# A change to a kernel

A Trainium2 kernel in raw Bass. Each change is traced through the code before it is run; then its result is given, and at the end why.

## The inputs

The reference program's inputs, by name, type and shape:

~~~text
x: float32 [4, 512, 512]
fside_BxS2xS2_0: float32 [4, 512, 512]
ctx_1024: float32 [4, 512, 256]
L0_attn_q_weight: float32 [512, 512]
L0_attn_k_weight: float32 [512, 512]
L0_attn_v_weight: float32 [512, 512]
L0_attn_o_weight: float32 [512, 512]
L0_attn_q_bias: float32 [512]
L0_attn_k_bias: float32 [512]
L0_attn_v_bias: float32 [512]
L0_attn_o_bias: float32 [512]
L0_ffn_router_w: float32 [8, 512]
L0_ffn_w1: float32 [2048, 512]
L0_ffn_b1: float32 [2048]
L0_ffn_w2: float32 [512, 2048]
L0_ffn_b2: float32 [512]
~~~

## The kernel

This version passes the check below. Parts that the changes do not touch are left out, as marked.

~~~python
from contextlib import ExitStack
import concourse.bass as bass
from concourse import mybir
F32, BF16, F16, U32 = mybir.dt.float32, mybir.dt.bfloat16, mybir.dt.float16, mybir.dt.uint32
ALU, ACT, AX = mybir.AluOpType, mybir.ActivationFunctionType, mybir.AxisListType
RMAX = bass.bass_isa.ReduceOp.max
P = 128
B, S, D = 4, 512, 512
T = B * S
NT = T // P
CT = D // P
HEADS, DH = 32, 16
# ... lines 13 to 19 left out
ROUND = 12582912.0
# ... lines 21 to 27 left out
FT = FF // P
FFH = D // 2
EPS = 1e-6
Q8 = 127.0
RING = 4
# ... lines 33 to 39 left out
class Own:
    def __init__(self, eng, sem):
        self.eng, self.sem, self.n = eng, sem, 0
    def __call__(self, ins):
        self.n += 1
        ins.then_inc(self.sem, 1)
        self.eng.wait_ge(self.sem, self.n)
def decoder_kernel(nc, x, fside, ctxw, wq, wk, wv, wo, wt, brows, router, w1, b1, w2, b2, out):
    ctx = ExitStack()
    with ctx:
        def sb(name, shape, dt=F32):
            return ctx.enter_context(nc.sbuf_tensor(name, shape, dt))
        def sem(name):
            return ctx.enter_context(nc.semaphore(name))
# ... lines 54 to 59 stand in the diff
        QTF = slab[2][:, 0:4096].bitcast(BF16)
        XF = [slab[3][:, 1024 * n:1024 * n + 1024] for n in range(1, 4)]
        SPLIT = slab[3][:, 4096:7168].bitcast(F16).rearrange("p (r s t) -> p r s t", r=3, s=2)
        WT3 = slab[3][:, 0:6144].rearrange("p (m i o) -> p m i o", m=3, i=CT)
        WR = slab[4][:, 0:4096].rearrange("p (r o d) -> p r o d", r=2, o=CT)
        WI = slab[4][:, 4096:6144].bitcast(BF16).rearrange("p (r o d) -> p r o d", r=2, o=CT)
        WTMP = slab[4][:, 6144:8192].rearrange("p (o d) -> p o d", o=CT)
        V = slab[4][:, :].rearrange("p (b g k c) -> p b g k c", b=B, g=NG, k=KB)
        DGI = slab[2][:, 5120:7168].rearrange("p (m d) -> p m d", d=D)
        DGS = slab[2][:, 4096:5120].rearrange("p (m d) -> p m d", d=D)
        SWI = slab[3][:, 6144:7680].rearrange("p (m d) -> p m d", d=D)
        CBP = slab[3][:, 0:768].bitcast(BF16).rearrange("p (m d) -> p m d", d=D)
# ... lines 72 to 77 left out
        CTX = slab[1][:, :].rearrange("p (g q) -> p g q", q=S)
        H2 = slab[1][:, :].rearrange("p (t d) -> p t d", d=D)
        DIN = (D, FFH)
        def tiles(n, lo, width, dt=F32):
            a = slab[n][:, lo:lo + (width * 4 if dt == F32 else width * 2)]
            a = a if dt == F32 else a.bitcast(dt)
            return a.rearrange("p (t d) -> p t d", t=4)
# ... lines 85 to 90 stand in the diff
            return (n // 2) % 2
        def batch(n):
            return 2 * (n % 2) + n // 4
        def width(n):
            return DIN[layer(n)]
        OWN_SLAB = (2, 4)
        LW = [[tiles(3, 4096 * c + 2048 * a, DIN[a]) for a in range(2)] for c in range(2)]
        LA = [tiles(3, 4096 * c + 3072, FFH) for c in range(2)]
        LXQ = [[tiles(m, 0, w, BF16) for w in DIN] for m in OWN_SLAB]
# ... lines 100 to 109 stand in the diff
        WRAW2 = slab[1][:, :].rearrange("p (o f) -> p o f", o=CT)
        def halves(ap, n):
            return ap.bitcast(F16).rearrange("p (s n f) -> p s n f", s=2, n=n)
        W1T, W2T = halves(slab[3][:, :], CT), halves(slab[4][:, :], FT)
        XG = slab[2][:, 0:4096].rearrange("p (t d) -> p t d", d=D)
        XGT = halves(slab[2][:, 4096:8192], CT)
        HID = [halves(slab[n][:, :], FT) for n in range(2)]
        SPREAD = slab[4][:, 0:DH * P]
# ... lines 118 to 124 stand in the diff
        identf, ones = sb("identf", [P, P]), sb("ones", [P, P])
        identb = sb("identb", [P, P], BF16)
        LWM = [HB[:, 0], HB[:, 1]]
        CXS = HB[:, 0:2]
        VST = HB[:, 2:4].rearrange("p r (k h c) -> p r k h c", k=KB, h=GH)
        stats = sb("stats", [P, NT, 6])
        mv = sb("mv", [P, NT, 2])
        ve, rstd, half = sb("ve", [P, NT]), sb("rstd", [P, NT]), sb("half", [P, NT])
        sw, swi, wamax = sb("sw", [P, 4, CT]), sb("swi", [P, 4, CT]), sb("wamax", [P, CT])
        brow = sb("brow", [4, D])
        hot = sb("hot", [P, S], BF16)
        PARTS = 3 * NC // B
        COMB, GROUP = HB[0:8, 0, 0:64].bitcast(BF16), HB[0:4, 0, 128:256]
        small = {n: sb(n, [P, CT * NC]) for n in ("mx", "mn", "cbias", "cmax", "ind", "pw", "inv", "pws", "sc")}
        tm, tmaxb, s0, s0i = sb("tm", [P, NC]), sb("tmaxb", [P, NC]), sb("s0", [P, NC]), sb("s0i", [P, NC])
        s0col = sb("s0col", [P, NT])
        AQ = sb("AQ", [P, 2, CT, NC])
# ... lines 142 to 145 left out
        MT = SWV[0:32, 0:128].bitcast(F16).rearrange("p (a q) -> p a q", a=2)
        rnd = sb("rnd", [P, 4])
        below = rnd[:, 2:4]
        bound, bounds, qk_scale = sb("bound", [P, 4]), sb("bounds", [P, 4]), sb("qk_scale", [P, 4])
        lr, ls, lsi = sb("lr", [P, CT]), sb("ls", [P, CT]), sb("lsi", [P, CT])
        roots = small["mx"][:, 2 * CT:4 * CT].rearrange("p (a i) -> p a i", a=2)
# ... lines 152 to 158 stand in the diff
            for d in shape:
                n *= d
            words = n if dt != BF16 else n // 2
            a = wbf[:, at[0]:at[0] + words]
            at[0] += words
# ... lines 164 to 186 left out
        RWRAW = route(D)
        LGT = route(S)
        assert at[0] <= 4096
        b1col = sb("b1col", [P, FT])
# ... lines 191 to 199 left out
        PS = ctx.enter_context(nc.psum_tensor("PS", [P, 8, 512], F32))
# ... lines 201 to 208 left out
        def bc(ap):
            return ap.unsqueeze(2).broadcast_to([P, ap.shape[1], CHUNK])
# ... lines 211 to 220 left out
        x_in = [sem(f"x_in{b}") for b in range(B)]
        w_in = [sem(f"w_in{m}") for m in range(4)]
        b_in, wt_in, dgi_ready, hot_ready, swi_ready, swi_out = (
            sem(n) for n in ("b_in", "wt_in", "dgi_ready", "hot_ready", "swi_ready", "swi_out"))
        hot_mm, dgo_ready = sem("hot_mm"), sem("dgo_ready")
        dve_own, pool_own = sem("dve_own"), sem("pool_own")
        consts = sem("consts")
        sw_ready, w_scaled, wi_ready, wb_tr, wb_out = (
            sem(n) for n in ("sw_ready", "w_scaled", "wi_ready", "wb_tr", "wb_out"))
        ve_ready, rstd_ready, rows_ready, rows_tr, rows_out = (
            sem(n) for n in ("ve_ready", "rstd_ready", "rows_ready", "rows_tr", "rows_out"))
        tm_ready, tmax_ready, qs_ready, q_dve, q_act, q_step = (
            sem(n) for n in ("tm_ready", "tmax_ready", "qs_ready", "q_dve", "q_act", "q_step"))
        cbt_ready, dg_ready, swrow_ready, cb_ready, cbp_ready, ab_ready = (
            sem(n) for n in ("cbt_ready", "dg_ready", "swrow_ready", "cb_ready", "cbp_ready", "ab_ready"))
        qk_mm, qk_scaled, qk_h, qk_l = (sem(n) for n in ("qk_mm", "qk_scaled", "qk_h", "qk_l"))
        bound_ready, bounds_ready, scale_ready, kp_ready, identh_ready = (
            sem(n) for n in ("bound_ready", "bounds_ready", "scale_ready", "kp_ready", "identh_ready"))
        split_out = [sem(f"split_out{r}") for r in range(3)]
        v_mm, v_scaled = sem("v_mm"), sem("v_scaled")
        qk_in = [sem(f"qk_in{r}") for r in range(RING)]
        s_ready, s_free, ms_ready, mt_ready, mt_copied = (
            sem(n) for n in ("s_ready", "s_free", "ms_ready", "mt_ready", "mt_copied"))
        mrow_in = [sem("mrow_in0"), sem("mrow_in1")]
        st_ready, probs, vst_ready, pv_done, cx_copied = (
            sem(n) for n in ("st_ready", "probs", "vst_ready", "pv_done", "cx_copied"))
        cx_out = [sem("cx_out0"), sem("cx_out1")]
        den_in = [sem("den_in0"), sem("den_in1")]
        rd_ready, rb_mm = sem("rd_ready"), sem("rb_mm")
# ... lines 250 to 259 stand in the diff
            sem(n) for n in ("lgt_ready", "logit_tr", "wt_tr", "wt_out", "rwt_ready", "logit_mm", "lg_ready", "lg_exp"))
        oh_ready, cum_ready, any_ready, rank_ready, dest_ready, meta_out, meta_in = (
            sem(n) for n in ("oh_ready", "cum_ready", "any_ready", "rank_ready", "dest_ready", "meta_out", "meta_in"))
        sid_ready, xg_zero = sem("sid_ready"), sem("xg_zero")
        xg_in = [sem(f"xg_in{t}") for t in range(ST)]
        sq_ready, b1_ready, f_mm, f_sum, f_top, f_scales, wt_lo, x_lo, gelu_done, hid_lo = (
            sem(n) for n in ("sq_ready", "b1_ready", "f_mm", "f_sum", "f_top", "f_scales", "wt_lo", "x_lo", "gelu_done", "hid_lo"))
        f1_mm, gelu_out, f2_mm, y_ready, y_out = (sem(n) for n in ("f1_mm", "gelu_out", "f2_mm", "y_ready", "y_out"))
# ... lines 268 to 279 left out
        SBANKS = (0, 2)
# ... lines 281 to 303 left out
        def _(sp):
            weights = (wq, wk, wv, wo)
            def load_w(m):
                sp.dma_start(WR[:, m % 2], weights[m].rearrange("(o p) d -> p o d", p=P)).then_inc(w_in[m], 16)
            def load_x(b):
                sp.dma_start(X[:, 4 * b:4 * b + 4], x[b].rearrange("(t p) d -> p t d", p=P)).then_inc(x_in[b], 16)
# ... lines 310 to 321 left out
            def load_qk(i, r):
                for a in range(2):
                    for m, dst in enumerate((QP, KP)):
                        src = QKS[m][:, bass.ds(i, 1), DH * a:DH * a + DH].rearrange("s i j h q -> j (s i) (h q)")
                        sp.dma_start(dst[LOW * a:LOW * a + MROW, r].rearrange("p h q -> p (h q)"),
# ... lines 327 to 352 left out
            def send_context(i, r):
                sp.wait_ge(cx_copied, i + 1)
                g = (i - r % 2) // 2 if isinstance(i, int) else (i - r % 2) * S
                for h in range(GH):
                    p0 = 64 * (r % 2) + DH * h
                    dst = CTX[p0:p0 + DH, g] if isinstance(i, int) else slab[1][p0:p0 + DH, bass.ds((i - r % 2) * (S // 2), S)]
                    sp.dma_start(dst, CXS[32 * h:32 * h + DH, r % 2]).then_inc(cx_out[r % 2], 16)
# ... lines 360 to 374 left out
                sp.wait_ge(c, 5 * 16 * (NI // 2))
            sp.dma_start(DENS[ROWS_A:P], DEN[ROWS_A:P]).then_inc(den_in[1], 16)
            sp.wait_ge(pv_done, KB * NI)
            for n in range(LSTEPS):
                if n >= 4:
# ... lines 380 to 385 stand in the diff
            sp.wait_ge(x2_done, 3)
            sp.dma_start(WRAW1, w1.rearrange("(j p) d -> p j d", p=P)).then_inc(w1_in, 16)
            for k, b in enumerate((0, 2, 1, 3)):
                sp.wait_ge(x2_done, k + 1)
                sp.dma_start(out[b].rearrange("(t p) d -> p t d", p=P), X[:, 4 * b:4 * b + 4]).then_inc(x2_out, 16)
# ... lines 391 to 398 left out
        def _(pool):
            own = Own(pool, pool_own)
            own(nc.gpsimd.memset(identf[:, :], 0.0))
            nc.gpsimd.affine_select(out=identf[:, :], in_=identf[:, :], compare_op=ALU.not_equal, fill=1.0, base=0,
                                    pattern=[[-1, P]], channel_multiplier=1).then_inc(consts, 1)
            own(nc.gpsimd.memset(half[:, :], -0.5))
            nc.gpsimd.memset(ones[:, :], 1.0).then_inc(consts, 1)
            own(nc.gpsimd.memset(rnd[:, 0:1], ROUND))
            nc.gpsimd.memset(rnd[:, 1:2], -ROUND).then_inc(consts, 1)
            def diagonal(dst, scale, signal):
                nc.gpsimd.tensor_tensor(dst.rearrange("p (o q) -> p o q", q=P),
                                        identf[:, :].unsqueeze(1).broadcast_to([P, CT, P]),
                                        scale.unsqueeze(2).broadcast_to([P, CT, P]), ALU.mult).then_inc(signal, 1)
# ... lines 412 to 419 left out
            def inv_std(lo, hi, k):
                pool.wait_ge(ve_ready, k)
                r, v, h = (by_chain(a[:, :])[:, :, lo:hi] for a in (rstd, ve, half))
# ... lines 423 to 440 left out
            def body(i, r):
# ... lines 442 to 446 left out
                if isinstance(i, int) and i in (EARLY, EARLY + 1):
                    n = 64 * (i - EARLY)
                    nc.gpsimd.tensor_copy(SPREAD.rearrange("p (r j) -> p r j", j=DH)[:, n:n + 64],
                                          identf[:, n:n + 64].unsqueeze(2).broadcast_to([P, 64, DH])).then_inc(consts, 1)
            steps(pool, body)
            pool.wait_ge(rb_mm, B * CT)
            diagonal(DGO, swi[:, 3], dgo_ready)
            quantise(2)
            inv_std(0, 1, 2)
            own(nc.gpsimd.memset(ls[:, :], 0.5))
            def root(n):
# ... lines 458 to 477 stand in the diff
            own(nc.gpsimd.memset(onesb[:, :], 1.0))
            own(nc.gpsimd.iota(sid, pattern=[[0, ST]], base=T, channel_multiplier=0))
            own(nc.gpsimd.tensor_copy(SMETA[:, :, 0], sid))
            nc.gpsimd.memset(SMETA[:, :, 1:4], 0.0).then_inc(sid_ready, 1)
            own(nc.gpsimd.iota(dest, pattern=[[P, NT]], base=0, channel_multiplier=1))
# ... lines 483 to 507 left out
        def _(dve):
            own = Own(dve, dve_own)
            dve.wait_ge(consts, 1)
            own(nc.vector.tensor_copy(identb[:, :], identf[:, :]))
            def weight(m):
                dve.wait_ge(w_in[m], 16)
                own(nc.vector.tensor_reduce(wamax[:, :], WR[:, m % 2], AX.X, ALU.max, apply_absolute_value=True))
                own(nc.vector.tensor_scalar(sw[:, m], wamax[:, :], 1.0 / QMAX, 1e-9, ALU.mult, ALU.max))
                nc.vector.reciprocal(swi[:, m], sw[:, m]).then_inc(sw_ready, 1)
            def statistics(lo, hi):
                for t in range(lo, hi):
                    ins = nc.vector.bn_stats(stats[:, t], X[:, t])
                own(ins)
            def moments(lo, hi):
                for t in range(NT):
                    if lo <= t // KB % 2 < hi:
                        ins = nc.vector.bn_aggr(mv[:, t], stats[:, t])
                own(ins)
                nc.vector.tensor_scalar(by_chain(ve[:, :])[:, :, lo:hi], by_chain(mv[:, :, 1])[:, :, lo:hi], LN_EPS, None,
                                        ALU.add).then_inc(ve_ready, 1)
            def norm(k):
# ... lines 529 to 531 left out
                for t in range(NT):
                    if t >= 4:
                        dve.wait_ge(rows_tr, NT * (k - 1) + t - 3)
                    nc.vector.tensor_scalar(HB[:, t % 4], X[:, t], mv[:, t, 0:1], rstd[:, t:t + 1],
                                            ALU.subtract, ALU.mult).then_inc(rows_ready, 1)
            def extremes(b):
                lo, hi = b * BCN // B, (b + 1) * BCN // B
                _, v = quantised(lo, hi)
                nc.vector.tensor_reduce(small["mx"][:, lo:hi], v, AX.X, ALU.max)
                own(nc.vector.tensor_reduce(small["mn"][:, lo:hi], v, AX.X, ALU.min))
            def bound_of_scores():
                dve.wait_ge(b_in, 16)
                own(nc.vector.memset(bound[:, :], 0.0))
                own(nc.vector.tensor_reduce(bound[:, 0:2], sw[:, 0:2], AX.X, ALU.max))
                own(nc.vector.tensor_reduce(qk_scale[0:4, 0:1], brow[:, :], AX.X, ALU.max, apply_absolute_value=True))
                nc.vector.tensor_scalar(bound[0:4, 2:4], identf[0:4, 0:2], qk_scale[0:4, 0:1], None,
                                        ALU.mult).then_inc(bound_ready, 1)
            def scales_of_scores():
                dve.wait_ge(bounds_ready, 1)
                own(nc.vector.scalar_tensor_tensor(bounds[:, 0:2], bounds[:, 0:2], QK_BOUND, bounds[:, 2:4], ALU.mult, ALU.add))
                nc.vector.scalar_tensor_tensor(qk_scale[:, 2:3], bounds[:, 0:1], QK_TOP ** -2.0, bounds[:, 1:2], ALU.mult,
                                               ALU.mult).then_inc(scale_ready, 1)
                own(nc.vector.reciprocal(bounds[:, 2:4], bounds[:, 0:2]))
                own(nc.vector.tensor_scalar(qk_scale[:, 0:2], bounds[:, 2:4], QK_TOP, None, ALU.mult))
            def chunk_bias_parts(k, ps, scale, part, first=0):
                y = CBY[:, first:first + part.shape[1]]
                dve.wait_ge(cb_ready, k)
                own(nc.vector.tensor_tensor(y, ps, scale, ALU.mult))
                for g in range(2):
                    own(nc.vector.tensor_copy(part, y))
                    ins = nc.vector.scalar_tensor_tensor(part if g else y, part, below[:, g:g + 1], y, ALU.mult, ALU.add)
# ... lines 563 to 565 left out
            def quantise(k, bias_parts):
                s = small
                flat = {n: s[n][:, :] for n in s}
                own(nc.vector.tensor_tensor(flat["sc"], flat["mx"], flat["mn"], ALU.add))
                own(nc.vector.tensor_scalar(flat["cbias"], flat["sc"], 0.5, None, ALU.mult))
                own(nc.vector.tensor_tensor(flat["mx"], flat["mx"], flat["cbias"], ALU.subtract))
                own(nc.vector.tensor_tensor(flat["mn"], flat["cbias"], flat["mn"], ALU.subtract))
                own(nc.vector.tensor_tensor(flat["cmax"], flat["mx"], flat["mn"], ALU.max))
                nc.vector.tensor_reduce(tm[:, :].rearrange("p (b n) -> p b n", b=B),
                                        s["cmax"][:, :].rearrange("p (b c n) -> p b n c", b=B, c=CT), AX.X,
# ... lines 576 to 580 left out
                def each_tile(ap):
                    return ap[:, :].rearrange("p (b n) -> p b n", b=B).unsqueeze(2).broadcast_to([P, B, CT, NC // B])
# ... lines 583 to 585 left out
                def passes(j, dst):
                    return nc.vector.scalar_tensor_tensor(flat[dst], flat["cmax"], 2.0 ** (7 - j), flat["mx"],
                                                          ALU.mult, ALU.is_gt)
                own(passes(0, "ind"))
                for j in range(7):
# ... lines 591 to 593 left out
                    own(nc.vector.scalar_tensor_tensor(flat["pw"], flat[now], 1.0, flat["pw"], ALU.add, ALU.mult))
# ... lines 595 to 597 left out
                own(nc.vector.reciprocal(flat["inv"], flat["sc"]))
                own(nc.vector.tensor_scalar(s0[:, :], s0[:, :], 1e-9, None, ALU.max))
                own(nc.vector.reciprocal(s0i[:, :], s0[:, :]))
                own(nc.vector.tensor_tensor(flat["mn"].rearrange("p (c b n) -> p c b n", b=B, c=CT), over_channels(s["cbias"]),
                                            s0i[:, :].rearrange("p (b n) -> p b n", b=B).unsqueeze(1).broadcast_to(
                                                [P, CT, B, NC // B]), ALU.mult))
                nc.vector.tensor_copy(CBX[k - 1].rearrange("p c (b g n) -> p (c b) g n", b=B, g=4),
                                      flat["mn"].rearrange("p (c n) -> p c n", n=NC // B).unsqueeze(2).broadcast_to(
                                          [P, CT * B, 4, NC // B]))
                for n, m in enumerate(((0, 1, 2), (3,))[k - 1]):
                    ins = nc.vector.tensor_scalar(pick[n].rearrange("p (b g n) -> p b g n", b=B, g=4),
                                                  s0i[0:4, :].rearrange("p (b n) -> p b n", b=B).unsqueeze(2).broadcast_to(
                                                      [4, B, 4, NC // B]), identf[0:4, m:m + 1], None, ALU.mult)
# ... lines 611 to 614 left out
                for lo, hi in ((0, Q_HALF), (Q_HALF, Q_DVE)):
                    part, v = quantised(lo, hi)
                    own(nc.vector.tensor_tensor(v, v, bc(s["cbias"][:, lo:hi]), ALU.subtract))
                    own(nc.vector.tensor_tensor(v, v, bc(s["inv"][:, lo:hi]), ALU.mult))
                    own(nc.vector.tensor_scalar(part, part, ROUND, ROUND, ALU.add, ALU.subtract))
# ... lines 620 to 627 left out
            own(nc.vector.tensor_copy(COMB.rearrange("p (t j) -> p t j", j=8), identb[0:8, 0:8].unsqueeze(1).broadcast_to([8, 16, 8])))
            own(nc.vector.tensor_copy(GROUP.rearrange("p (b g j) -> p b g j", b=4, g=4),
                                      identf[0:4, 0:4].unsqueeze(1).unsqueeze(3).broadcast_to([4, 4, 4, 8])))
# ... lines 631 to 650 left out
            for m in range(2):
                ins = nc.vector.tensor_tensor(AQ[:, m], s0[:, :].unsqueeze(1).broadcast_to([P, CT, NC]),
                                              sw[:, m].unsqueeze(2).broadcast_to([P, CT, NC]), ALU.mult)
# ... lines 654 to 657 left out
            def rest(u):
                dve.wait_ge(qk_h, u + 1)
                nc.vector.tensor_tensor(SPLIT[:, u % 3, 1], XF[u % 3], SPLIT[:, u % 3, 0], ALU.subtract).then_inc(qk_l, 1)
# ... lines 661 to 676 left out
            nc.vector.tensor_copy(identh, identf[:, :]).then_inc(identh_ready, 1)
            def maxima(i, r):
                for j, ahead, x, n in pairs(i):
                    ring, bank = (r + ahead) % RING, SBANKS[x % 2]
                    dve.wait_ge(s_ready, 8 * j + x + 1)
                    nc.vector.tensor_reduce(NM[:, ring].rearrange("p (a x) -> p a x", a=2)[:, :, x], PS[:, bank:bank + 2, :], AX.X,
                                            ALU.max, negate=True).then_inc(s_free, 1)
                    if x == 7:
# ... lines 685 to 689 left out
                        nc.vector.scalar_tensor_tensor(MS_PARTS[:, 1], nm, 1.0 / ROW_UNIT, MS_PARTS[:, 0], ALU.mult,
                                                       ALU.subtract).then_inc(ms_ready, 1)
# ... lines 692 to 702 left out
            for n in range(B * CT):
                if n == 0:
                    dve.wait_ge(den_in[0], 16)
                    nc.vector.reciprocal(RECIP[0:ROWS_A], DENS[0:ROWS_A]).then_inc(rd_ready, 1)
                if n == 2 * CT:
                    dve.wait_ge(den_in[1], 16)
                    nc.vector.reciprocal(RECIP[ROWS_A:P], DENS[ROWS_A:P]).then_inc(rd_ready, 1)
# ... lines 710 to 714 left out
            def bias_parts():
                dve.wait_ge(swi_out, 4)
                chunk_bias_parts(2, PS[:, 7:8], SWIO.unsqueeze(1), CBPO.unsqueeze(1))
            quantise(2, bias_parts)
            def residual(t):
                dve.wait_ge(o_scaled, t + 1)
                nc.vector.tensor_tensor(X[:, t], X[:, t], HB[:, t % 4], ALU.add).then_inc(x1_done, 1)
# ... lines 722 to 730 left out
            residual(NT - 1)
            dve.wait_ge(x1_done, NT)
            for b in (0, 2):
                statistics(KB * b, KB * b + KB)
            moments(0, 1)
# ... lines 736 to 749 stand in the diff
                if n < 2:
                    b = 2 * n + 1
                    statistics(KB * b, KB * b + KB)
                if n == 0:
                    second_norm(1)
# ... lines 755 to 757 left out
                    second_norm(n + 2)
                if n in (4, 5):
                    finish(n - 2)
                if n == 5:
                    moments(0, 1)
# ... lines 763 to 770 stand in the diff
                own(nc.vector.tensor_scalar(lmax[:, :, 0:ic], lmax[:, :, 0:ic], EPS, None, ALU.max))
                own(nc.vector.reciprocal(lr[:, 0:ic], lmax[:, 1, 0:ic]))
                nc.vector.tensor_tensor(lr[:, 0:ic], lr[:, 0:ic], lmax[:, 0, 0:ic], ALU.mult).then_inc(l_ratio, 1)
# ... lines 774 to 784 stand in the diff
                nc.vector.tensor_tensor(wi, wi, PS[:, 4 * c + 3:4 * c + 4, 0:w].broadcast_to([P, 4, w]),
                                        ALU.mult).then_inc(l_xs, 1)
            def steps_of_rounding(n):
                c, xi, wi = chain(n), xin(n), LW[chain(n)][layer(n)]
                dve.wait_ge(l_xs, n + 1)
                nc.vector.tensor_reduce(lmax[:, 0], xi, AX.X, ALU.max, apply_absolute_value=True)
# ... lines 791 to 801 stand in the diff
                for t in range(4):
                    dve.wait_ge(l_mm, 4 * n + t + 1)
                    nc.vector.scalar_tensor_tensor(LH[c][:, t], PS[:, 4 * c + (2, 3, 0, 1)[t]], lsc[c][:, 0, t:t + 1],
                                                   ROWW[c], ALU.mult, ALU.mult).then_inc(l_h, 1)
            def finish(n):
                c = chain(n)
                if layer(n) == 0:
                    dve.wait_ge(l_silu, 2 * (n // 4) + c + 1)
                    own(nc.vector.tensor_tensor(LA[c], LH[c][:, :, 0:FFH], LH[c][:, :, FFH:D], ALU.mult))
                else:
                    b = batch(n)
                    dve.wait_ge(l_h, 4 * n + 4)
                    nc.vector.tensor_tensor(X[:, 4 * b:4 * b + 4], X[:, 4 * b:4 * b + 4], LH[c], ALU.add
# ... lines 815 to 819 left out
            for n in range(LSTEPS):
# ... lines 821 to 826 left out
            product(LSTEPS - 1)
            finish(LSTEPS - 1)
# ... lines 829 to 831 left out
            nc.vector.tensor_reduce(fsum[:, 1:2], b1col[:, :], AX.X, ALU.max, apply_absolute_value=True).then_inc(b1_ready, 1)
# ... lines 833 to 840 left out
            own(nc.vector.tensor_reduce(mxl, LG, AX.X, ALU.max))
            nc.vector.tensor_tensor(LG, LG, mxl.unsqueeze(2).broadcast_to([P, NT, E]), ALU.subtract).then_inc(lg_ready, 1)
            dve.wait_ge(lg_exp, 1)
            own(nc.vector.tensor_reduce(mxl, PR, AX.X, ALU.add))
            own(nc.vector.reciprocal(wgt, mxl))
            own(nc.vector.tensor_tensor(PR, PR, wgt.unsqueeze(2).broadcast_to([P, NT, E]), ALU.mult))
# ... lines 847 to 854 left out
            own(nc.vector.tensor_tensor(OH, iota8.unsqueeze(1).broadcast_to([P, 2 * NT, E]),
                                        idxf.rearrange("p k t -> p (k t)").unsqueeze(2).broadcast_to([P, 2 * NT, E]),
                                        ALU.is_equal))
            nc.vector.tensor_copy(OHB, OH).then_inc(oh_ready, 1)
            def prefix(total, a, b, count):
                src, step = total, 1
                while step < count:
                    dst = a if src is not a else b
                    own(nc.vector.tensor_copy(dst[:, 0:step], src[:, 0:step]))
                    own(nc.vector.tensor_tensor(dst[:, step:count], src[:, step:count], src[:, 0:count - step], ALU.add))
                    src, step = dst, 2 * step
# ... lines 866 to 869 left out
            own(nc.vector.tensor_tensor(TOT, at_end, TOT, ALU.subtract))
            own(nc.vector.tensor_tensor(CUMB, PS[:, 2, 0:2 * NT * E].rearrange("p (t e) -> p t e", e=E), TOT, ALU.add))
            own(nc.vector.tensor_tensor(CUMA, CUMB, OH, ALU.mult))
            own(nc.vector.tensor_reduce(cnt, CUMA, AX.X, ALU.add))
# ... lines 874 to 878 left out
            own(nc.vector.tensor_tensor(META[:, :, 1], cnt[:, 0:NT], cnt[:, NT:2 * NT], ALU.add))
            own(nc.vector.tensor_copy(META[:, :, 2], mv[:, :, 0]))
            own(nc.vector.tensor_copy(META[:, :, 3], rstd[:, :]))
# ... lines 882 to 884 left out
            own(nc.vector.tensor_tensor(wgt, at_end, wgt, ALU.subtract))
            own(nc.vector.tensor_tensor(mxl, PS[:, 4, 0:NT], wgt, ALU.add))
            own(nc.vector.scalar_tensor_tensor(mxl, mxl, -1.0 - 2 * SLOTS, anyk, ALU.add, ALU.mult))
            nc.vector.tensor_scalar(dest, mxl, float(2 * SLOTS), None, ALU.add).then_inc(dest_ready, 1)
            def low(n):
# ... lines 890 to 893 left out
                nc.vector.scalar_tensor_tensor(part[:, 1], ps, fw[:, n // FT:n // FT + 1], part[:, 0], ALU.mult,
                                               ALU.subtract).then_inc(wt_lo, 1)
# ... lines 896 to 900 left out
            own(nc.vector.reciprocal(fbound[:, 0:1], froot[:, 0:1]))
            own(nc.vector.tensor_scalar(fback1, fbound[:, 0:1], 1.0 / W_TOP, None, ALU.mult))
            own(nc.vector.scalar_tensor_tensor(fbound[:, 1:2], fbound[:, 0:1], X_NORM, ftop[:, 1:2], ALU.mult, ALU.add))
            own(nc.vector.reciprocal(fhid, fbound[:, 1:2]))
# ... lines 905 to 914 left out
            own(nc.vector.reciprocal(fback2, froot[:, 1:2]))
# ... lines 916 to 923 left out
            def low_rows(t):
                dve.wait_ge(rows_out, 2 * NT + t + 1)
                nc.vector.tensor_tensor(XGT[:, 1, :, P * t:P * t + P], PS[:, 6 + t % 2].rearrange("p (c q) -> p c q", c=CT),
                                        XGT[:, 0, :, P * t:P * t + P], ALU.subtract).then_inc(x_lo, 1)
            for t in range(ST):
                dve.wait_ge(xg_in[t], 16)
                dve.wait_ge(rows_tr, 2 * NT + t - 3)
                nc.vector.tensor_scalar(HB[:, t % 4], XG[:, t], SMETA[:, t, 2:3], SMETA[:, t, 3:4],
                                        ALU.subtract, ALU.mult).then_inc(rows_ready, 1)
# ... lines 933 to 935 left out
            for n in range(2 * FT):
                h, j = n // FT, n % FT
                dve.wait_ge(gelu_out, n + 1)
                nc.vector.scalar_tensor_tensor(HID[h][:, 1, j], HB[:, n % 4], fhid, HID[h][:, 0, j], ALU.mult,
                                               ALU.subtract).then_inc(hid_lo, 1)
            for t in range(ST):
                dve.wait_ge(f2_mm, t + 1)
                own(nc.vector.scalar_tensor_tensor(YR[:, t % 2], PS[:, 4 + t % 2], fback2, b2row, ALU.mult, ALU.add))
                nc.vector.scalar_tensor_tensor(XG[:, t], YR[:, t % 2], SMETA[:, t, 1:2], XG[:, t], ALU.mult,
                                               ALU.add).then_inc(y_ready, 1)
        @block.tensor
        def _(pe):
# ... lines 948 to 984 left out
            for m in range(3):
                pe.wait_ge(dgi_ready, m + 1)
                nc.tensor.matmul(PS[:, m, :], ones[:, :], DGI[:, m], start=True, stop=True).then_inc(swi_ready, 1)
            pe.wait_ge(dg_ready, 2)
            for n in range(2):
                nc.tensor.matmul(PS[:, 4 + n, :], ones[:, :], DGS[:, n], start=True, stop=True).then_inc(swrow_ready, 1)
# ... lines 991 to 1006 left out
            for u in range(NT):
# ... lines 1008 to 1013 left out
                for q in range(2):
                    for i in range(CT):
                        nc.tensor.matmul(PS[:, qk_banks(u) + q, :], WB[:, m, i, P * o:P * o + P], QT[:, 2 * half + q, i],
# ... lines 1017 to 1026 left out
                for i in range(CT):
                    nc.tensor.matmul(PS[:, 6 + u % 2, :], QT[:, u // 4, i, P * (u % 4):P * (u % 4) + P], WB[:, 2, i],
# ... lines 1029 to 1036 left out
            def scores(i, r, lo, hi):
                for j, ahead, x, n in pairs(i, lo, hi):
                    ring, bank = (r + ahead) % RING, SBANKS[x % 2]
# ... lines 1040 to 1043 left out
                    for a in range(2):
                        rows = slice(LOW * a, LOW * a + MROW)
                        ins = nc.tensor.matmul(PS[:, bank + a, :], QP[rows, ring, p, P * t:P * t + P], KP[rows, ring, p, :],
# ... lines 1047 to 1121 left out
            nc.tensor.matmul(PS[:, 6, :], ones[:, :], DGO, start=True, stop=True).then_inc(swi_ready, 1)
            chunk_bias(2, 3, (7,))
            pe.wait_ge(q_dve, 3)
            for t in range(NT):
# ... lines 1126 to 1130 left out
                for i in range(CT):
                    nc.tensor.matmul(PS[:, t % 4, :], QT[:, t // 4, i, P * (t % 4):P * (t % 4) + P], WB[:, 3, i], start=i == 0,
# ... lines 1133 to 1139 left out
            def turn_maxima(n):
                c = chain(n)
                if n >= 2:
                    pe.wait_ge(l_h, 4 * (n - 1))
                for a, m, ready in ((1, LWM[c], l_wmax), (0, LXM[c], l_max)):
                    pe.wait_ge(ready, n + 1)
# ... lines 1146 to 1157 stand in the diff
                pe.wait_ge((l_xq, l_wq)[k], n + 1)
                if k:
                    pe.wait_ge(l_out, 3 * n + 1)
                for i in range(width(n) // P):
                    for t in range(4):
                        ins = nc.tensor.transpose(ps[:, S * i + P * t:S * i + P * t + P],
                                                  (LXQ, LWQ)[k][c][layer(n)][:, t, P * i:P * i + P], identb[:, :])
                ins.then_inc(l_qt, 1)
            turn_maxima(0)
# ... lines 1167 to 1174 stand in the diff
                if more:
                    spread_roots(n + 1)
                turn(n, 1)
                pe.wait_ge(l_out, 3 * n + 3)
                for t in range(4):
                    for i in range(ic):
                        ins = nc.tensor.matmul(PS[:, 4 * c + (2, 3, 0, 1)[t]], LXT[c][layer(n)][:, i, P * t:P * t + P],
                                               LWT[c][layer(n)][:, i], start=i == 0, stop=i == ic - 1)
                    ins.then_inc(l_mm, 1)
            pe.wait_ge(l_h, 8 * B)
            norm(2)
            pe.wait_ge(rw_in, 16)
            for i in range(CT):
                ins = nc.tensor.transpose(PS[:, 0, E * i:E * i + E], RWRAW[0:E, P * i:P * i + P], identf[0:E, 0:E])
# ... lines 1189 to 1197 left out
            for q in range(KB):
                ins = nc.tensor.transpose(PS[:, 0, P * q:P * q + P], LGT[:, P * q:P * q + P], identf[:, :])
# ... lines 1200 to 1209 left out
            for k, (lo, hi) in enumerate(((0, 2), (2, 3))):
                pe.wait_ge(sq_ready, k + 1)
                nc.tensor.matmul(PS[:, 3 - k, 256 + lo:256 + hi], ones[:, :], fsum[:, lo:hi], start=True, stop=True).then_inc(f_mm, 1)
            for n in range(2 * FT):
# ... lines 1214 to 1217 left out
                for i in range(CT):
                    raw = WRAW1[:, n, P * i:P * i + P] if n < FT else WRAW2[:, i, P * (n - FT):P * (n - FT) + P]
                    ins = nc.tensor.transpose(PS[:, WBANK[n % 4], P * i:P * i + P], raw, identf[:, :])
# ... lines 1221 to 1248 left out
        def _(act):
            def weight(m):
                act.wait_ge(wb_tr, m + 1)
                nc.scalar.activation(WB[:, m], WTRB, ACT.Copy).then_inc(wb_out, 1)
            def norm(k, dst=HT, count=NT):
                for t in range(count):
                    n = NT * (k - 1) + t
                    act.wait_ge(rows_tr, n + 1)
                    nc.scalar.activation(HT[:, t // 4, :, P * (t % 4):P * (t % 4) + P] if dst is HT
                                         else dst[:, 0, :, P * t:P * t + P], PS[:, 8 - norm_banks(k) + t % norm_banks(k)].rearrange(
                                             "p (c q) -> p c q", c=CT), ACT.Copy).then_inc(rows_out, 1)
            def round_weight(m):
# ... lines 1261 to 1263 left out
                for o in range(CT):
                    nc.scalar.activation(WTMP[:, o], WR[:, m % 2, o], ACT.Identity, bias=rnd[:, 0:1],
                                         scale=swi[:, m, o:o + 1]).then_inc(w_scaled, 1)
# ... lines 1267 to 1269 left out
                nc.scalar.activation(WI[:, m % 2], WTMP[:, :, :], ACT.Identity, bias=rnd[:, 1:2]).then_inc(wi_ready, 1)
            def quantise(k):
# ... lines 1272 to 1274 left out
                for bias, scale in ((small["ind"], None), (None, small["inv"])):
                    for q in range(lo, hi):
                        part, _ = quantised(q, q + 1)
                        nc.scalar.activation(part, part, ACT.Identity, bias=bias[:, q:q + 1] if bias else rnd[:, 0:1],
                                             scale=scale[:, q:q + 1] if scale else 1.0).then_inc(q_step, 1)
                    count_q[0] += hi - lo
                    act.wait_ge(q_step, count_q[0])
                nc.scalar.activation(a, a, ACT.Identity, bias=rnd[:, 1:2]).then_inc(q_step, 1)
                count_q[0] += 1
                act.wait_ge(q_step, count_q[0])
                for q in range(lo, hi):
                    part, _ = quantised(q, q + 1)
                    ins = nc.scalar.activation(QTF[:, CHUNK * q:CHUNK * q + CHUNK], part, ACT.Copy,
                                               scale=small["pws"][:, q:q + 1])
# ... lines 1289 to 1302 left out
            for n, row in enumerate((SWV, SWO)):
                act.wait_ge(swrow_ready, n + 1)
                nc.scalar.activation(row[:, :], PS[:, 4 + n], ACT.Copy).then_inc(swi_out, 1)
# ... lines 1306 to 1321 left out
            def body(i, r):
                for t in range(16):
# ... lines 1324 to 1327 left out
                    nc.scalar.activation(PROB[:, k, 2 * a + p], PS[:, st_bank(t), :], ACT.Exp,
                                         scale=score_scale).then_inc(probs, 1)
# ... lines 1330 to 1332 left out
            copy_context(NI - 1, RING - 1)
            act.wait_ge(swi_ready, 4)
            nc.scalar.activation(SWIO, PS[:, 6, :], ACT.Copy).then_inc(swi_out, 1)
            quantise(2)
            def silu(n):
# ... lines 1338 to 1346 stand in the diff
                act.wait_ge(l_scaled, 4 * n + 4)
                nc.scalar.activation(LWQ[c][a], LW[c][a], ACT.Identity, bias=rnd[:, 1:2]).then_inc(l_wq, 1)
                if n and layer(n - 1) == 0:
                    silu(n - 1)
                act.wait_ge(l_rowt, n + 1)
                nc.scalar.activation(ROWW[c], PS[:, 4 * c], ACT.Copy).then_inc(l_out, 1)
                for k, dst in enumerate((LXT, LWT)):
                    ps = PS[:, 4 * c + 2 * (1 - k):4 * c + 2 * (1 - k) + 2].rearrange("p a b -> p (a b)").bitcast(BF16)
                    act.wait_ge(l_qt, 2 * n + k + 1)
                    nc.scalar.activation(dst[c][a], ps[:, 0:4 * width(n)].rearrange("p (i t) -> p i t", t=S),
                                         ACT.Copy).then_inc(l_out, 1)
            norm(2)
            act.wait_ge(l_h, 8 * B)
# ... lines 1360 to 1367 left out
            for n in range(2 * FT):
# ... lines 1369 to 1372 left out
                if n < FT:
                    dst, ps = W1T[:, 0, :, P * n:P * n + P], ps.rearrange("p (c q) -> p c q", c=CT)
                else:
                    dst = W2T[:, 0, n - FT]
                nc.scalar.activation(dst, ps, ACT.Copy, scale=fw[:, n // FT:n // FT + 1]).then_inc(wt_out, 1)
# ... lines 1378 to 1380 left out
            for n in range(2 * FT):
# ... lines 1382 to 1385 left out
                nc.scalar.activation(HB[:, n % 4], PS[:, n % 4], ACT.Gelu, bias=b1col[:, j:j + 1],
                                     scale=fback1).then_inc(gelu_done, 1)
                act.wait_ge(gelu_done, n + 1)
                nc.scalar.activation(HID[h][:, 0, j], HB[:, n % 4], ACT.Copy, scale=fhid).then_inc(gelu_out, 1)
# ... lines 1390 to 1415 left out
~~~

## The check

Each version is built for the chip and then run in the instruction-level simulator with its race detector on. The run must end, and the outputs must be finite and agree with the reference within bounds. A version can fail by a data race, a semaphore race, a deadlock, NaN or inf, wrong values, a read of memory that it has not written, or a refusal by the build. The simulator fills memory that was never written with NaN and refuses most reads of bytes that still belong to an earlier tile.

## Change 1, to the kernel above

~~~diff
--- before.py
+++ after.py
@@ -54,6 +54,7 @@
         def dram(name, shape, dt=F32):
             return nc.dram_tensor(name, shape, dt, kind="Internal").ap()
         slab = [sb(f"slab{i}", [P, 8192]) for i in range(5)]
+        WB = sb("WB", [P, 4, CT, D], BF16)
         X = slab[0][:, :].rearrange("p (t d) -> p t d", d=D)
         HT = slab[1][:, :].rearrange("p (b c t) -> p b c t", b=B, c=CT)
         QT = slab[2][:, 0:4096].bitcast(BF16).rearrange("p (b c t) -> p b c t", b=B, c=CT)
@@ -85,6 +86,7 @@
         def turned(n, lo, w):
             return slab[n][:, lo:lo + w * 2].bitcast(BF16).rearrange("p (i t) -> p i t", i=w // P)
         LSTEPS = 2 * B
+        wbf = WB[:, :, :, :].rearrange("p a b c -> p (a b c)").bitcast(F32)
         def chain(n):
             return n % 2
         def layer(n):
@@ -100,10 +102,12 @@
         LWQ = [[tiles(m, 1024, w, BF16) for w in DIN] for m in OWN_SLAB]
         LXT = [[turned(m, 2048, w) for w in DIN] for m in OWN_SLAB]
         LWT = [[turned(m, 3072, w) for w in DIN] for m in OWN_SLAB]
-        LXM = [slab[m][:, 2048:2560] for m in OWN_SLAB]
+        LXM = [slab[m][:, 6144:6656] for m in OWN_SLAB]
         LH = [tiles(m, 4096, D) for m in OWN_SLAB]
-        DIAG = [slab[m][:, 6144:7680].rearrange("p (a d) -> p a d", a=3) for m in OWN_SLAB]
         ROWW = [slab[m][:, 7680:8192] for m in OWN_SLAB]
+        ABSX, ABSW = (wide.rearrange("p (t d) -> p t d", t=4) for wide in (wbf[:, 0:2048], wbf[:, 2048:4096]))
+        def absolute(where, n):
+            return where[:, :, 0:width(n)]
         def xin(n):
             return H2[:, 4 * batch(n):4 * batch(n) + 4] if layer(n) == 0 else LA[chain(n)]
         WRAW1 = slab[2][:, :].rearrange("p (j d) -> p j d", d=D)
@@ -118,7 +122,6 @@
         DENS, RECIP = slab[4][:, 2048:2560], slab[4][:, 2560:3072]
         EARLY = NI - RING
         ROWS_A = (B - 1) * NG * GH
-        WB = sb("WB", [P, 4, CT, D], BF16)
         WOT = sb("WOT", [P, CT, D])
         HB = sb("HB", [P, 4, D])
         SWV, SWO = sb("SWV", [P, D]), sb("SWO", [P, D])
@@ -152,7 +155,6 @@
         lmax = small["mx"][:, 0:2 * CT].rearrange("p (a i) -> p a i", a=2)
         lsc = [small["sc"][:, 2 * CT * c:2 * CT * (c + 1)].rearrange("p (a i) -> p a i", a=2) for c in range(2)]
         lin = [small["inv"][:, 2 * CT * c:2 * CT * (c + 1)].rearrange("p (a i) -> p a i", a=2) for c in range(2)]
-        wbf = WB[:, :, :, :].rearrange("p a b c -> p (a b c)").bitcast(F32)
         at = [0]
         def route(*shape, dt=F32):
             n = 1
@@ -250,10 +252,10 @@
         norm_done = sem("norm_done")
         o_mm, o_scaled, x1_done = (sem(n) for n in ("o_mm", "o_scaled", "x1_done"))
         lw_in = [sem(f"lw_in{n}") for n in range(4)]
-        l_max, l_maxt, l_ratio, l_root, l_diag, l_row, l_xs, l_scale, l_scaled, l_xq, l_wq, l_qt, l_rowt, l_out = (
-            sem("l_" + n) for n in ("max", "maxt", "ratio", "root", "diag", "row", "xs", "scale", "scaled", "xq", "wq", "qt",
+        l_xabs, l_wabs, l_h2, l_max, l_maxt, l_ratio, l_root, l_roots, l_row, l_xs, l_scale, l_xscaled, l_scaled, l_xq, l_wq, l_qt, l_rowt, l_out = (
+            sem("l_" + n) for n in ("xabs", "wabs", "h2", "max", "maxt", "ratio", "root", "roots", "row", "xs", "scale", "xscaled", "scaled", "xq", "wq", "qt",
                                     "rowt", "out"))
-        l_wmax, l_mm, l_h, l_silu, l_diagw = sem("l_wmax"), sem("l_mm"), sem("l_h"), sem("l_silu"), sem("l_diagw")
+        l_wmax, l_mm, l_h, l_silu = sem("l_wmax"), sem("l_mm"), sem("l_h"), sem("l_silu")
         x2_done, x2_out, w1_in, w2_in, b12_in, rw_in, meta_init = (
             sem(n) for n in ("x2_done", "x2_out", "w1_in", "w2_in", "b12_in", "rw_in", "meta_init"))
         lgt_ready, logit_tr, wt_tr, wt_out, rwt_ready, logit_mm, lg_ready, lg_exp = (
@@ -380,6 +382,7 @@
                     sp.wait_ge(l_wq, n - 3)
                 src = (fside, ctxw)[layer(n)][batch(n)]
                 sp.dma_start(LW[chain(n)][layer(n)], src.rearrange("(o p) d -> p o d", p=P)).then_inc(lw_in[n % 4], 16)
+            sp.wait_ge(l_wmax, LSTEPS)
             sp.dma_start(RWRAW[0:E], router).then_inc(rw_in, 16)
             sp.dma_start(b1col[:, :], b1.rearrange("(j p) -> p j", p=P), allow_slow_non_contiguous=True).then_inc(b12_in, 16)
             sp.dma_start(b2row, b2.unsqueeze(0).broadcast_to([P, D])).then_inc(b12_in, 16)
@@ -458,20 +461,15 @@
                 w = width(n) // P
                 pool.wait_ge(l_ratio, n + 1)
                 nc.gpsimd.tensor_tensor(lsi[:, 0:w], lr[:, 0:w], ls[:, 0:w], ALU.pow).then_inc(l_root, 1)
-            def weight_diagonal(n):
-                c = chain(n)
-                pool.wait_ge(l_scale, n + 1)
-                nc.gpsimd.tensor_tensor(DIAG[c][:, 2].rearrange("p (o q) -> p o q", q=P),
-                                        identf[:, :].unsqueeze(1).broadcast_to([P, CT, P]),
-                                        lsc[c][:, 1].unsqueeze(2).broadcast_to([P, CT, P]), ALU.mult).then_inc(l_diagw, 1)
             for n in range(LSTEPS):
                 root(n)
                 if n == 1:
                     inv_std(1, 2, 3)
                 if n == 5:
                     inv_std(0, 1, 4)
-                weight_diagonal(n)
             inv_std(1, 2, 5)
+            pool.wait_ge(l_max, LSTEPS)
+            pool.wait_ge(l_wmax, LSTEPS)
             own(nc.gpsimd.memset(tri[:, :], 1.0))
             own(nc.gpsimd.affine_select(out=tri[:, :], in_=tri[:, :], compare_op=ALU.is_ge, fill=0.0, base=0,
                                         pattern=[[1, P]], channel_multiplier=-1))
@@ -736,14 +734,14 @@
             def second_norm(n):
                 dve.wait_ge(rstd_ready, 2 + n // 4)
                 for t in range(4 * batch(n), 4 * batch(n) + 4):
-                    ins = nc.vector.tensor_scalar(H2[:, t], X[:, t], mv[:, t, 0:1], rstd[:, t:t + 1], ALU.subtract,
-                                                  ALU.mult)
-                own(ins)
+                    nc.vector.tensor_scalar(H2[:, t], X[:, t], mv[:, t, 0:1], rstd[:, t:t + 1], ALU.subtract,
+                                            ALU.mult).then_inc(l_h2, 1)
+            def largest_of_tiles(dst, a, signal):
+                own(nc.vector.tensor_tensor(a[:, 0:2], a[:, 0:2], a[:, 2:4], ALU.max))
+                nc.vector.tensor_tensor(dst, a[:, 0], a[:, 1], ALU.max).then_inc(signal, 1)
             def weight_maxima(n):
-                dve.wait_ge(lw_in[n % 4], 16 * (n // 4 + 1))
-                nc.vector.tensor_reduce(LWM[chain(n)][:, 0:width(n)],
-                                        LW[chain(n)][layer(n)].rearrange("p t d -> p d t"), AX.X, ALU.max,
-                                        apply_absolute_value=True).then_inc(l_wmax, 1)
+                dve.wait_ge(l_wabs, n + 1)
+                largest_of_tiles(LWM[chain(n)][:, 0:width(n)], absolute(ABSW, n), l_wmax)
             def meanwhile(n):
                 if n + 1 < LSTEPS:
                     weight_maxima(n + 1)
@@ -763,8 +761,12 @@
             def scales(n):
                 c, w, xi, wi = chain(n), width(n), xin(n), LW[chain(n)][layer(n)]
                 ic = w // P
-                nc.vector.tensor_reduce(LXM[c][:, 0:w], xi.rearrange("p t d -> p d t"), AX.X, ALU.max,
-                                        apply_absolute_value=True).then_inc(l_max, 1)
+                if layer(n) == 0:
+                    dve.wait_ge(l_xabs, 2 * (n // 4) + c + 1)
+                    largest_of_tiles(LXM[c][:, 0:w], absolute(ABSX, n), l_max)
+                else:
+                    nc.vector.tensor_reduce(LXM[c][:, 0:w], xi.rearrange("p t d -> p d t"), AX.X, ALU.max,
+                                            apply_absolute_value=True).then_inc(l_max, 1)
                 dve.wait_ge(l_maxt, n + 1)
                 own(nc.vector.tensor_reduce(lmax[:, :, 0:ic], PS[:, 4 * c:4 * c + 2, 0:w].rearrange(
                     "p a (i q) -> p a i q", q=P), AX.X, ALU.max))
@@ -774,11 +776,7 @@
                 dve.wait_ge(l_ratio, n + 1)
                 dve.wait_ge(l_root, n + 1)
                 own(nc.vector.tensor_scalar(roots[:, 1, 0:ic], lsi[:, 0:ic], EPS, None, ALU.max))
-                own(nc.vector.reciprocal(roots[:, 0, 0:ic], roots[:, 1, 0:ic]))
-                nc.vector.tensor_tensor(DIAG[c][:, 0:2, 0:w].rearrange("p a (i q) -> p a i q", q=P),
-                                        identf[:, :].unsqueeze(1).unsqueeze(1).broadcast_to([P, 2, ic, P]),
-                                        roots[:, :, 0:ic].unsqueeze(3).broadcast_to([P, 2, ic, P]),
-                                        ALU.mult).then_inc(l_diag, 1)
+                nc.vector.reciprocal(roots[:, 0, 0:ic], roots[:, 1, 0:ic]).then_inc(l_roots, 1)
                 meanwhile(n)
                 dve.wait_ge(l_row, 2 * n + 2)
                 nc.vector.tensor_tensor(xi, xi, PS[:, 4 * c + 2:4 * c + 3, 0:w].broadcast_to([P, 4, w]), ALU.mult)
@@ -791,11 +789,6 @@
                 own(nc.vector.tensor_reduce(lmax[:, 1], wi, AX.X, ALU.max, apply_absolute_value=True))
                 own(nc.vector.tensor_scalar(lsc[c], lmax, EPS, 1.0 / Q8, ALU.max, ALU.mult))
                 nc.vector.reciprocal(lin[c], lsc[c]).then_inc(l_scale, 1)
-                dve.wait_ge(l_scale, n + 1)
-                for t in range(4):
-                    ins = nc.vector.tensor_scalar(xi[:, t], xi[:, t], lin[c][:, 0, t:t + 1], ROUND, ALU.mult, ALU.add)
-                own(ins)
-                nc.vector.tensor_scalar(LXQ[c][layer(n)], xi, ROUND, None, ALU.subtract).then_inc(l_xq, 1)
             def product(n):
                 c = chain(n)
                 dve.wait_ge(l_out, 3 * n + 3)
@@ -1146,12 +1139,15 @@
                     for i in range(width(n) // P):
                         ins = nc.tensor.transpose(PS[:, 4 * c + a, P * i:P * i + P], m[:, P * i:P * i + P], identf[:, :])
                 ins.then_inc(l_maxt, 1)
+            def in_every_row(bank, column):
+                return nc.tensor.matmul(bank, column.broadcast_to([P, P]), identf[:, :], start=True, stop=True)
             def spread_roots(n):
-                c, w = chain(n), width(n)
-                pe.wait_ge(l_diag, n + 1)
+                c = chain(n)
+                pe.wait_ge(l_roots, n + 1)
                 for a in range(2):
-                    nc.tensor.matmul(PS[:, 4 * c + 2 + a, 0:w], ones[:, :], DIAG[c][:, a, 0:w], start=True,
-                                     stop=True).then_inc(l_row, 1)
+                    for i in range(width(n) // P):
+                        ins = in_every_row(PS[:, 4 * c + 2 + a, P * i:P * i + P], roots[:, a, i:i + 1])
+                    ins.then_inc(l_row, 1)
             def turn(n, k):
                 c = chain(n)
                 ps = PS[:, 4 * c + 2 * (1 - k):4 * c + 2 * (1 - k) + 2].rearrange("p a b -> p (a b)").bitcast(BF16)
@@ -1167,8 +1163,10 @@
             spread_roots(0)
             for n in range(LSTEPS):
                 c, ic, more = chain(n), width(n) // P, n + 1 < LSTEPS
-                pe.wait_ge(l_diagw, n + 1)
-                nc.tensor.matmul(PS[:, 4 * c, :], ones[:, :], DIAG[c][:, 2], start=True, stop=True).then_inc(l_rowt, 1)
+                pe.wait_ge(l_scale, n + 1)
+                for t in range(4):
+                    ins = in_every_row(PS[:, 4 * c, P * t:P * t + P], lsc[c][:, 1, t:t + 1])
+                ins.then_inc(l_rowt, 1)
                 if more:
                     turn_maxima(n + 1)
                 turn(n, 0)
@@ -1338,9 +1336,31 @@
                 act.wait_ge(l_h, 4 * n + 4)
                 gate = LH[chain(n)][:, :, 0:FFH]
                 nc.scalar.activation(gate, gate, ACT.Silu).then_inc(l_silu, 1)
+            def magnitude_of_w(n):
+                act.wait_ge(lw_in[n % 4], 16 * (n // 4 + 1))
+                if n:
+                    act.wait_ge(l_wmax, n)
+                nc.scalar.activation(absolute(ABSW, n), LW[chain(n)][layer(n)], ACT.Abs).then_inc(l_wabs, 1)
+            def magnitude_of_x(n):
+                before = 2 * (n // 4) + chain(n)
+                act.wait_ge(l_h2, 4 * before + 4)
+                if n:
+                    act.wait_ge(l_max, 4 * (n // 4) + chain(n) if chain(n) else n - 2)
+                nc.scalar.activation(absolute(ABSX, n), xin(n), ACT.Abs).then_inc(l_xabs, 1)
+            magnitude_of_w(0)
+            magnitude_of_x(0)
             for n in range(LSTEPS):
-                c, a = chain(n), layer(n)
+                if n + 1 < LSTEPS:
+                    magnitude_of_w(n + 1)
+                    if layer(n + 1) == 0:
+                        magnitude_of_x(n + 1)
+                c, a, xi = chain(n), layer(n), xin(n)
                 act.wait_ge(l_scale, n + 1)
+                for t in range(4):
+                    nc.scalar.activation(xi[:, t], xi[:, t], ACT.Identity, bias=rnd[:, 0:1],
+                                         scale=lin[c][:, 0, t:t + 1]).then_inc(l_xscaled, 1)
+                act.wait_ge(l_xscaled, 4 * n + 4)
+                nc.scalar.activation(LXQ[c][a], xi, ACT.Identity, bias=rnd[:, 1:2]).then_inc(l_xq, 1)
                 for t in range(4):
                     nc.scalar.activation(LW[c][a][:, t], LW[c][a][:, t], ACT.Identity, bias=rnd[:, 0:1],
                                          scale=lin[c][:, 1, t:t + 1]).then_inc(l_scaled, 1)
~~~

### Trace

1. The hunks in order.
 - WB is allocated earlier, and `wbf` moves with it.
 - LXM moves from slab m columns 2048:2560 to 6144:6656. DIAG is gone. ABSX is wbf 0:2048 and ABSW is wbf 2048:4096.
 - Semaphores l_xabs, l_wabs, l_h2, l_roots and l_xscaled are added; l_diag and l_diagw go.
 - SP waits l_wmax >= 8 before the RWRAW load.
 - Pool loses `weight_diagonal` and waits for l_max and l_wmax 8 before the route buffers.
 - DVE: `second_norm` increments l_h2 per tile; maxima fold absolute values; DIAG writes and the rounding of x leave.
 - PE: `in_every_row` matmuls with a broadcast column as stationary operand and identf as moving operand.
 - ACT: `magnitude_of_w`, `magnitude_of_x` and the rounding of x are added.

2. Space and shapes. WB is only moved in order, so the total is unchanged. ABSX is [P,4,512] fp32, 2048 words; both fill WB's 4096 words exactly (4*4*512 bf16 = 4096 fp32). `absolute(...,n)` gives [P,4,512] or [P,4,256]. `LXM` at 6144:6656 occupies the old DIAG range, below ROWW at 7680. LH spans 4096:6144, so LXM does not touch it. LXT at 2048 no longer overlaps LXM.

3. Values of the broadcast matmul. The stationary is `column.broadcast_to([P, P])`, lhsT[k,m] = col[k]; the moving is identf, so out[m,n] = sum_k col[k]*I[k,n] = col[n]. The old form, ones^T @ diag, gave col[n] as well. A step of 0 along the free dimension stays within a partition. Each matmul writes 128 columns with start=True into a bank holding earlier columns: only bits are cleared, never data, and nothing accumulates across slices, so the columns stand. For `lsc` with four t, 512 columns of bank 4c are filled.

4. Is WB free when ACT first writes ABSW? `magnitude_of_w(0)` writes wbf 2048:4096, which is WB[:,2:4], and WB[:,3] is the stationary weight of the output projection, read by PE as `WB[:, 3, i]` for all NT tiles. ACT waits only lw_in[0] >= 16 there. What precedes it on ACT is `quantise(2)`, then the part left out before `def silu` (the scaling of o_mm into HB with o_scaled). Since DVE's `residual` waits o_scaled t+1 and HB is ACT's destination, the o_scaled producer is ACT reading PS after o_mm. Those copies would stand in that part; the gap between `quantise(2)` and `def silu` is a single line or none. `quantise(2)` is at 1335, `def silu` at 1337.

5. The gap above needs care. In the new numbering 1338 to 1346 "stand in the diff", whose hunk starts at line 1338 with `act.wait_ge(l_h, 4 * n + 4)`. Thus `quantise(2)` is directly followed by `def silu(n)`, with no omitted line. The o_scaled copies must then be inside ACT's `quantise`, or on another engine. In DVE, lines 722 to 730 are left out, and `o_scaled` has to be incremented by an engine that reads PSUM. Pool cannot read PSUM, and DVE waits for it, so ACT is the producer. ACT's `quantise` ends in lines 1289 to 1302 partly, followed by the SWV/SWO copies. Its `k == 2` branch cannot be seen there, but no printed ACT line produces o_scaled.

6. The hunk header lines give a check: `@@ -1338,9 +1336,31 @@` opens on three context lines, 1338 `act.wait_ge(l_h, 4 * n + 4)`, 1339 `gate`, 1340 `nc.scalar.activation(gate...)`. Old 1341 is `for n in range(LSTEPS):`. So the order is quantise(2), def silu, loop, nothing between. The scaling is either within lines 1289 to 1302 in a definition, or DVE's 722 to 730. If `quantise` did not cover it on ACT, the residual wait would come from a DVE-side product with ACT idle. The passing code's LWQ writes on slab 2, 4 rely on l_scale, which comes after x1_done on DVE.

7. Can ACT reach ABSW before WB[:,3] is read? If o_scaled is produced on DVE (722 to 730: a `residual` run behind, as `residual(NT - 1)` after it suggests a loop "wait o_mm; scale into HB; o_scaled; an earlier tile's residual"), then ACT gets no ordering with PE's output projection from its own stream. The shape fits: nine lines, a loop over NT scaling PS[:, t%4] by s0col and SWO's row into HB with `scalar_tensor_tensor`, incrementing o_scaled, then an earlier tile's residual, with `residual(NT - 1)` closing it. `residual` waiting its own engine's semaphore at t+1 is the usual form of this file (compare `dve.wait_ge(l_scale, n + 1)` on DVE). `SWO` and `s0col` are a row and a column of factors, and ACT's scale operand cannot apply a full row. So DVE is the producer.

8. ACT at `magnitude_of_w(0)` is then gated by lw_in[0] only. SP's first LW load, at n=0, follows `sp.wait_ge(pv_done, KB * NI)`; for n<4 the printed gate `if n >= 4` leads to omitted line 380 region only. LW[0][0] is slab 3 columns 0:2048, free after attention, so the load can complete before the projection. ACT's `quantise(2)` ends with writes to QTF parts, on which later tiles of PE's projection depend: PE's `pe.wait_ge(q_dve, 3)` precedes the sixteen-tile product, and its q_act wait precedes those later tiles. So on ACT's queue, immediately after its last QTF part, comes `Abs` into wbf 2048:4096, while PE may still have reads of `WB[:, 3, i]` to do. No wait on o_mm, x1_done or l_h2 lies in front of it: `magnitude_of_x(0)` with l_h2 >= 4 comes after `magnitude_of_w(0)`.

9. Could lw_in order it? SP would have to wait for x1_done or o_mm before the first LW load. Printed: `sp.wait_ge(pv_done, KB * NI)`, then the loop, whose n<4 trips show no wait. In the loop `if n >= 4:` is followed by omitted text ending at `sp.wait_ge(l_wq, n - 3)`, which is within that branch. The first loads are therefore unordered with the projection.

10. The old code did not need that order: LW was in slab 3, and DVE's `weight_maxima(0)` was queued behind the residuals. The move to ACT lifts the reader past the projection, and the destination is WB[:,3]'s words (wbf 3072:4096 is map 3). The race is ACT write against PE read.

11. The remaining handshakes. l_h2: `magnitude_of_x(n)` uses before = 2*(n//4)+c; n=0 gives 4, n=1 gives 8, n=4 gives 12, n=5 gives 16, matching batches 0, 2, 1, 3 in `second_norm` order. ABSX reuse: n=1 waits l_max >= 1, n=4 waits l_max >= 2, n=5 waits 5. All correct. ABSW: magnitude n waits l_wmax n. ABSX readers and the in-place fold precede these increments.

12. Deadlock. ACT at step 0 issues magnitude_of_w(1), which waits l_wmax 1, then magnitude_of_x(1), which waits l_h2 8 and l_max 1; DVE's second_norm(1) sits in meanwhile(0), after l_max 1 and l_roots, whose inputs need no ACT work. At n=3 ACT waits l_h2 12 and l_max 2 before l_scale; DVE's second normals come in `meanwhile` of earlier steps. No cycle is seen. DVE's LA write in `finish` precedes l_scale, and x rounding in place on ACT ends before reuse by l_xq and l_qt.

13. RWRAW and Pool's tri, onesb writes lie in wbf: the added l_wmax 8 and l_max 8 waits cover the ABS buffers. Own increments there are on separate semaphores.

14. Weighing: the riskiest access is `magnitude_of_w(0)` into WB[:,3] with only lw_in ahead of it, against the output projection's reads. The projection's sixteen tiles take long and the load lands earlier, so overwritten weights could also spoil values, but the unordered pair is met first. The forecast is a data race, with the residual doubt resting on left-out lines 722 to 730, on ACT's quantise tail and on the lines before the load.

Verdict before the run: it fails with a data race (chance of passing: 30 in 100).

### Result

The version failed with a data race.

~~~text
RaceCondition: Single-core race (core 0)
WRITE(WB) without proper synchronization with prior op READ(WB) which is PE instruction #2508, but this WRITE is only synchronized with PE instructions through #2487.
Prior Instruction I-4683 :  PE Matmult out=[dt.float32@PS_set+1536:[[4096, 128], [1, 512]]] in=[dt.bfloat16@WB_set+6144:[[8192, 128], [1, 512]], dt.bfloat16@slab2_set+384:[[16384, 128], [1, 128]]] start_tensor_calc=True stop_tensor_calc=False tile_size=(128, 128) tile_position=(0, 0) 
Current Instruction I-7382 : ACT Activation wait:S[lw_in0]>=16 out=[dt.float32@WB_set+2048:[[4096, 128], [1, 2048]]] in=[dt.float32@slab3_set:[[8192, 128], [1, 2048]], 0, 1, 0] func=ActivationFunctionType.Abs  update:S[l_wabs]++1
~~~

## Trying a fix

Step 8 found it: PE #2508 reads `WB[:, 3, 0]` at bf16 offset 6144, inside ACT I-7382's float32 write at 2048 over 2048 words, gated by `lw_in0` alone. ACT needs `x1_done` at NT, the count DVE awaits; later magnitudes inherit it, and SP's loads stay early.

~~~diff
--- before.py
+++ after.py
@@ -1348,4 +1348,5 @@
                     act.wait_ge(l_max, 4 * (n // 4) + chain(n) if chain(n) else n - 2)
                 nc.scalar.activation(absolute(ABSX, n), xin(n), ACT.Abs).then_inc(l_xabs, 1)
+            act.wait_ge(x1_done, NT)
             magnitude_of_w(0)
             magnitude_of_x(0)
~~~

The last residual follows the last projection tile through `o_scaled`, so `x1_done` at NT puts every `WB[:, 3]` read before the first Abs. DVE defines and calls `weight_maxima` only after its own wait for that count, so no cycle appears, unless the residuals need later ACT work, which no printed line shows. The remaining risk is a second fault hidden in the new rounding or in left-out lines; the printed handshakes recount cleanly. Chance of passing: 83 in 100.

The patched version passed the check.

The run confirms that the wait closes the reported race and adds no deadlock; the patched version was not run on a chip. It cures the fault, though the residuals it also awaits are more than the reads of `WB[:, 3]` require. The forecast's link through `o_scaled` rests on left-out lines. No other printed place needs the same mending.

## Why change 1 failed

The deciding rule is that engines are ordered only by semaphores, which the architecture page of the Trainium skill states. Before the change, `weight_maxima(0)` wrote no words of WB, and DVE issued it after its own `dve.wait_ge(x1_done, NT)`. A run on a chip could give wrong values: if the `Abs` lands first, PE multiplies by the bits of |w| instead of by the output weights (not run).

The trace in hindsight. The trace's forecast was right. Steps 8 to 10 decided it.

Steps 4 and 5 are false in "the o_scaled producer is ACT" and "ACT is the producer": had ACT waited for the projection's tiles before this write, it would be ordered past #2508. Step 7 turned this to DVE, a guess on left-out lines that fits the message. Step 4 is also false in "the part left out before `def silu`" and in placing `quantise(2)` at 1335: it is line 1336, directly above `def silu` at 1337. Its "stationary weight" is false as well: in that matmul the `QT` slice is the stationary operand and `WB[:, 3, i]` is the moving one, which does not change the race. Step 5 is also false in "the new numbering": 1338 is the old line number, as `@@ -1338,9 +1336,31 @@` shows.

Steps 8 and 9 are false in "omitted line 380 region" and "followed by omitted text": `sp.wait_ge(l_wq, n - 3)` stands directly under `if n >= 4:`, with nothing left out between.

The result settles the doubts about ACT's quantise tail and the lines before the load. Recounted, step 11's waits (4, 8, 12, 16; l_max 1, 2, 5) hold. Step 12 is false in "whose inputs need no ACT work": DVE's first `l_max` waits `l_xabs >= 1` and its first `l_wmax` waits `l_wabs >= 1`, both from ACT. That adds no cycle, since ACT issues `magnitude_of_w(0)` and `magnitude_of_x(0)` before its loop. The patched version keeps that order and passed.

To carry over. When work moves to another engine and writes scratch that overlays a buffer, check that the new engine's waits, directly or through what they are themselves ordered after, cover the last access to those words by another engine. A wait for the input load covers it only where the load itself is ordered after that access.
